# A change to a kernel

A Trainium2 kernel in raw Bass. Each change is traced through the code before it is run; then its result is given, and at the end why.

## The inputs

From the reference program:

~~~python
kernel_name = 'mk_gnn_resnorm_d2_gnn_r8_24be26'
~~~

The reference program's inputs, by name, type and shape:

~~~text
x: float32 [12500, 64]
src: int32 [212500]
dst: int32 [212500]
edge_attr_16: float32 [212500, 16]
L0_gnn_W1: float32 [144, 64]
L0_gnn_b1: float32 [64]
L0_gnn_W2: float32 [144, 64]
L0_gnn_b2: float32 [64]
L0_gnn_W3: float32 [144, 64]
L0_gnn_b3: float32 [64]
L1_gnn_W_edge: float32 [2, 64, 16]
L1_gnn_b_edge: float32 [2, 64]
L1_gnn_W_pre: float32 [2, 64, 192]
L1_gnn_b_pre: float32 [2, 64]
L1_gnn_W_post: float32 [2, 64, 1024]
L1_gnn_b_post: float32 [2, 64]
L1_gnn_W_lin: float32 [2, 64, 64]
L1_gnn_b_lin: float32 [2, 64]
L1_gnn_bn_gamma: float32 [2, 64]
L1_gnn_bn_beta: float32 [2, 64]
~~~

## The kernel

This version passes the check below. Parts that the changes do not touch are left out, as marked.

~~~python
from contextlib import ExitStack
import numpy as np
import concourse.bass as bass
from concourse import mybir
F32 = mybir.dt.float32
I32 = mybir.dt.int32
I16 = mybir.dt.int16
BF16 = mybir.dt.bfloat16
F16 = mybir.dt.float16
ALU = mybir.AluOpType
ACT = mybir.ActivationFunctionType
AX_X = mybir.AxisListType.X
N, E, D, FE = 12500, 212500, 64, 16
P = 128
# ... lines 15 to 17 left out
NG = -(-E // (GE * SLOTS)) * SLOTS
EP = NG * GE
CH = 512
NCH = -(-N // CH)
NP = NCH * CH
assert N + P <= NP
B = CH // P
BLOCKS = -(-N // P)
QUAD = 4
# ... lines 27 to 31 left out
KC = D + 3 * FE + 1
GC = 11
KINDS = "EPEP"
TURN = len(KINDS)
POS_P = [p for p in range(TURN) if KINDS[p] == "P"]
POS_E = [p for p in range(TURN) if KINDS[p] == "E"]
OF_E = slice(POS_E[0], None, 2)
OF_P = slice(POS_P[0], None, 2)
NQ = len(POS_E)
KT = 38
# ... lines 42 to 48 left out
WIN = 11
HI_A = 46
HI_B = BLOCKS - 2 * HI_A
SUB_B = 6
WX = 4
PARTS = 3 * D
# ... lines 55 to 59 left out
LAYERS = 2
def gate(eng):
    eng.nop(nofuse=True)
class Chip:
# ... lines 64 to 66 left out
    def scope(self, ctx):
# ... lines 68 to 70 left out
        sb = lambda name, shape, dt=F32: ctx.enter_context(nc.sbuf_tensor(name + tag, shape, dt))
        ps = lambda name, shape, dt=F32: ctx.enter_context(nc.psum_tensor(name + tag, shape, dt))
        sems = []
        def sem(name):
            sems.append(nc.alloc_semaphore(name + tag))
            return sems[-1]
# ... lines 77 to 92 left out
class WeightSteps:
# ... lines 94 to 120 left out
        self.parts = [(k, m, P if m < 2 or k == 0 else D) for k in range(3) for m in range(3)]
    def folded(self, n, rows):
        return self.p_fold[rows, n // 8, n % 8, :]
    def load(self, eng):
        for to, of in self.loads:
            eng.dma_start(to, of).then_inc(self.s_w, 16)
    def tensor(self, pe, ident):
# ... lines 128 to 131 left out
        pe.transpose(p_t[:, 3, :], self.wl[:, :], ident[0:D, 0:D]).then_inc(self.s_t, 1)
        pe.wait_ge(self.s_embed, 1)
        pe.wait_ge(self.s_one, 2)
        for n, (k, m, rows) in enumerate(self.parts):
# ... lines 136 to 147 left out
    def scalar(self, nc, act, own):
# ... lines 149 to 152 left out
        nc.scalar.copy(self.embed[0:D, :], p_t[:, 2, :]).then_inc(self.s_embed, 1)
# ... lines 154 to 158 left out
        for n, (k, m, rows) in enumerate(self.parts):
            to = lambda half: w.post[half, m, k * D:(k + 1) * D]
# ... lines 161 to 176 left out
def prepare(chip, x_pad, src_cols, dst_pad, dst_cols, heads, col_ends, col_heads, firsts, slot_heads, flags, parts,
# ... lines 178 to 182 left out
    with ExitStack() as ctx:
        sb, ps, sem = chip.scope(ctx)
# ... lines 185 to 189 left out
        first = sb("first", [P, NG], I32)
# ... lines 191 to 216 left out
        rows = sb("rows", [1, 2, NG], I32)
# ... lines 218 to 256 left out
        def _(sp):
# ... lines 258 to 262 left out
            sp.dma_start(rows[:, :, :], heads.rearrange("(a r) g -> a r g", a=1)).then_inc(s_rows, 16)
# ... lines 264 to 266 left out
            for n in range(PIECES):
                sp.wait_ge(s_low, n + 1)
                sp.dma_start(piece_rows(parts, n), chip.hs[:, n * PIECE:(n + 1) * PIECE, :]).then_inc(s_parts, 16)
# ... lines 270 to 295 left out
        def _(pool):
            iota = lambda out, pattern, base, step: pool.iota(out, pattern, base=base, channel_multiplier=step,
                                                              allow_small_or_imprecise_dtypes=True)
            pool.memset(chip.ident[:, :], 0.0).then_inc(s_zero, 1)
# ... lines 300 to 313 left out
        def _(v):
# ... lines 315 to 362 left out
            v.scalar_tensor_tensor(out=turns[:, 2, :], in0=turns[:, 0, :], scalar=1.0, in1=turns[:, 1, :],
                                   op0=ALU.add, op1=ALU.mult).then_inc(s_wins, 1)
# ... lines 365 to 455 left out
        def _(act):
# ... lines 457 to 459 left out
            act.dma_start(first[:, :], heads[0:1, :].broadcast_to([P, NG])).then_inc(s_nxt, 16)
            act.dma_start(nxt[:, :], dst_cols[1][:, 0:NG * G]).then_inc(s_nxt, 16)
            def highest(n):
                act.wait_ge(s_x[n % 2], 16 * (n // 2 + 1))
                nc.scalar.copy(piece(n, 0), xs[:, n % 2]).then_inc(s_high, 1)
            def middle(n):
                act.wait_ge(s_rest, n + 1)
                nc.scalar.copy(piece(n, 1), xs[:, n % 2]).then_inc(s_mid, 1)
# ... lines 468 to 493 left out
        before = load_entry(chip, eng, 1, entry, 0, NG * NP // P)
# ... lines 495 to 500 left out
        before = read(row + 1, 0, NGC * most)
# ... lines 502 to 504 left out
    both = eng.value_load(table[0:1, bass.ds(k + 1, 1)], min_val=0, max_val=(QUAD_BASE + 1) * QUADS)
# ... lines 506 to 514 left out
class DegreeSteps:
    def __init__(self, sb, sem, acc, rows):
        self.counts, self.rows = acc[KC - 1:KC, :], rows
        self.d = sb("degrees", [P, 8, NP // P])
        self.one = sb("one", [P, 1])
        self.s_cnt, self.s_in, self.s_max, self.s_log, self.s_rows, self.s_out = (
            sem(f"s_deg_{n}") for n in ("cnt", "in", "max", "log", "rows", "out"))
    def view(self, n):
        return self.rows[n].rearrange("(p r) -> p r", p=P)
    def scalar(self, nc, act):
        d = self.d
        act.dma_start(self.rows[0].rearrange("(a n) -> a n", a=1), self.counts).then_inc(self.s_cnt, 16)
# ... lines 527 to 547 left out
def conv_pass(chip, layer, table, src_cols, ea_cols, W, bias, out_rows, counted, degree_rows=None):
    nc = chip.nc
    acc, hs, adj = chip.acc, chip.hs, chip.adj
    first, last = layer == 0, layer == LAYERS
    hots = list(range(TURN)) if first else POS_P
    H = len(hots)
    nth = {pos: n for n, pos in enumerate(hots)}
    M = KC if first else D
    WINDOWS, BASE = (0 if first else 2), 4
    EM = NQ * GC
    SPLIT = 2 * HI_A * WIN
    BANK = HI_A * WIN
    EA = 3 * FE + 1
    WIDE = PARTS + EA + 1 if first else PARTS
    with ExitStack() as ctx:
        sb, ps, sem = chip.scope(ctx)
        idx = sb("idx", [P, len(POS_P), GC], I32)
        data = sb("data", [P, len(POS_P), GC, WIDE], BF16)
# ... lines 566 to 578 stand in the diff
        part_s = sb("part_s", [P, QUAD, D + 1])
        conv = sb("conv", [P, QUAD, D])
        far_low = sb("far_low", [P, P], F16)
        far_high = conv[:, :, :].rearrange("p b f -> p (b f)").bitcast(F16)[:, 0:BLOCKS * WX]
# ... lines 583 to 589 stand in the diff
        if first:
            ea = sb("ea", [P, 2, GC, FE])
            rare_ea = sb("rare_ea", [P, GC, FE])
            dense_ea = sb("dense_ea", [P, GC, EA + 1], BF16)
        p_count = ps("p_count", [P, 2, 2, CH])
        p_end = ps("p_end", [P, CH])
        p_z = ps("p_z", [P, CH])
        p_part = ps("p_part", [P, CH])
        p_node = ps("p_node", [P, CH])
        s_idx = [sem(f"s_idx{p}") for p in range(len(POS_P))]
        s_row = [sem(f"s_row{p}") for p in range(len(POS_P))]
        s_w = sem("s_w")
        s_pick = sem("s_pick")
        s_hs = sem("s_hs")
# ... lines 604 to 609 stand in the diff
        s_part_x = sem("s_part_x")
        s_added_x = sem("s_added_x")
        s_near = sem("s_near")
        s_idx_x = sem("s_idx_x")
        s_row_x = sem("s_row_x")
        s_ea_x = sem("s_ea_x")
# ... lines 616 to 624 left out
        s_z = sem("s_z")
        s_zs = sem("s_zs")
# ... lines 627 to 634 left out
        s_far_zs = sem("s_far_zs")
# ... lines 636 to 652 left out
        def seldom(eng, kind, body):
            total = eng.value_load(chip.rare[0:1, kind:kind + 1], min_val=0, max_val=NGC * BLOCKS * P)
            with eng.If(total > 0):
                with eng.Fori(0, KT) as k:
                    body(k)
        def further_windows_of(eng, body):
            seldom(eng, 0 if first else 1, lambda k: [repeats(
                eng, chip.cregs, WINDOWS, k * TURN + (pos + 1), lambda m, x, pos=pos: body(k, pos, m, x), NP // P)
                for pos in hots])
        def far_turns(eng, body):
            seldom(eng, 2, lambda k: [repeats(
                eng, chip.eregs, 0, k * NQ + (q + 1), lambda m, x, q=q: body(k, q, m, x), BLOCKS * P // WX + 1)
                for q in range(NQ)])
        done_with = lambda pos: [q for q, p in enumerate(POS_E) if p + 1 == pos]
        dense_before = lambda pos: sum(p + 1 < pos for p in POS_E)
        @block.sync
        def _(sp):
# ... lines 670 to 678 left out
            def bring(k, q):
                sp.wait_ge(s_z, k * NQ + (q + 1))
# ... lines 681 to 687 left out
            if first:
# ... lines 689 to 693 left out
            with sp.Fori(0, KT) as k:
                for pos in range(TURN):
                    if first:
# ... lines 697 to 699 left out
                    elif pos in POS_E:
                        bring(k, POS_E.index(pos))
                    if pos == POS_P[-1]:
                        finished_quads(sp, quads_of(sp, chip.quads, k - 1), store)
            finished_quads(sp, quads_of(sp, chip.quads, KT - 1), store)
            sp.wait_ge(s_out, 32 + 16 * QUADS)
        @block.gpsimd
        def _(pool):
            def further(k, pos, m, x):
                pool.wait_ge(s_idx_x, x)
                gate(pool)
                for j in range(GC):
                    pool.indirect_dma_start(
                        out=rare_data[:, j, 0:PARTS], out_offset=None, in_=table[:, :],
# ... lines 714 to 716 left out
            with pool.Fori(0, KT) as k:
                for p, pos in enumerate(POS_P):
                    pool.wait_ge(s_idx[p], k + 1)
                    pool.wait_ge(s_part, k * H + (nth[pos] + 1))
                    gate(pool)
                    for j in range(GC):
                        pool.indirect_dma_start(
                            out=data[:, p, j, 0:PARTS], out_offset=None, in_=table[:, :],
# ... lines 725 to 727 left out
        def _(pe):
            columns = lambda pos: slice(0, WIDE) if pos in POS_P else slice(PARTS, PARTS + EA)
            def rows_of_edges(pos, slot, j):
                return data[:, slot, j, :] if slot is not None else dense_ea[:, j, 0:EA]
            def products(pos, slot):
                par = nth[pos] % 2
                for j in range(GC):
                    mm = pe.matmul(p_part[:, columns(pos)], hot[:, par, j, :],
# ... lines 736 to 751 stand in the diff
                    if pos not in POS_P:
                        mm = pe.matmul(to(EA), rare_data[:, j, PARTS:PARTS + EA], rare_hot[:, j, :],
                                       start=(j == 0), stop=(j == GC - 1))
                        continue
                    with_ea = lambda start, stop: pe.matmul(to(M), rare_data[:, j, 2 * D:2 * D + M], rare_hot[:, j, :],
                                                            start=start, stop=stop)
                    if j < GC - 1:
                        with_ea(j == 0, False)
                    for part in range(2):
                        mm = pe.matmul(to(D), rare_data[:, j, part * D:(part + 1) * D], rare_hot[:, j, :],
                                       start=False, stop=False)
                return with_ea(False, True) if pos in POS_P else mm
# ... lines 764 to 770 left out
            def far(k, q, m, x):
                for i in range(GC):
                    pe.wait_ge(s_far_pair, x * GC + (i + 1 - GC))
                    gate(pe)
                    pe.matmul(p_count[:, 0, 0, 0:BLOCKS * WX], far_low[:, :], far_high,
                              start=(i == 0), stop=(i == GC - 1)).then_inc(s_far_count, 1)
                pe.wait_ge(s_far_adj, x)
                gate(pe)
                for hi in range(BLOCKS):
                    mm = pe.matmul(p_z[0:WX, 0:PARTS], far_adj[:, hi, :], hs[:, hi, :],
                                   start=(hi == 0), stop=(hi == BLOCKS - 1))
                mm.then_inc(s_far_z, 1)
# ... lines 783 to 796 stand in the diff
                gate(pe)
                by_feature(n).then_inc(s_by_feature, 1)
            def by_window(k, pos, slot):
                n = nth[pos]
# ... lines 801 to 807 stand in the diff
                for i in range(GC):
                    m = q * GC + i
                    if count and first:
                        pe.wait_ge(s_pair, k * EM + (m + 1))
                        pe.wait_ge(s_adj, k * EM + (m + 1))
# ... lines 813 to 820 left out
                        for a in range(2):
                            mm = pe.matmul(p_count[:, m % 2, a, 0:BANK], low_hot[:, q % 2, i, :],
                                           high_hot[:, m % 2, a * BANK:(a + 1) * BANK], start=True, stop=True)
                        mm.then_inc(s_count, 1)
                    if i == 0 and first:
# ... lines 826 to 828 left out
                    if i == 0 and not first:
                        pe.wait_ge(s_load[(q + 1) % 2], k * (8 * NQ) + 16 * ((q + 1) // 2 + 1 - q % 2))
                        gate(pe)
                    for hi in range(i * BLOCKS // GC, (i + 1) * BLOCKS // GC):
                        mm = pe.matmul(p_z[:, 0:PARTS], adj[:, (q + 1) % 2, hi, :], hs[:, hi, :],
# ... lines 834 to 836 left out
                mm.then_inc(s_z, 1)
            def scatter(k, q, added):
                pe.wait_ge(s_zs, k * NQ + (q + 1))
                pe.wait_ge(s_to_window, k * NQ + (q + 1))
                pe.wait_ge(s_dense_added, k * NQ + (q + 1))
# ... lines 842 to 850 stand in the diff
                    for m in range(3):
                        at = hs[:, bass.ds(n * QUAD + b, 1), m * D:(m + 1) * D].rearrange("p a f -> p (a f)")
                        mm = pe.matmul(p_z[0:D, b * P:(b + 1) * P], at, chip.identb[:, :], start=(m == 0), stop=(m == 2))
                mm.then_inc(s_turned, 1)
                pe.wait_ge(s_sums_in, n + 1)
                pe.wait_ge(s_part_s, n + 1)
                gate(pe)
                for b in range(QUAD):
                    mm = pe.matmul(p_part[:, b * (D + 1):(b + 1) * (D + 1)], sums[:, b * P:(b + 1) * P], wsum[:, :],
                                   start=True, stop=True)
                mm.then_inc(s_sums, 1)
# ... lines 862 to 864 left out
                for b in range(QUAD):
                    mm = pe.matmul(p_node[:, b * D:(b + 1) * D], h_t[:, b * P:(b + 1) * P], wa[:, :], start=True, stop=True)
                mm.then_inc(s_own, 1)
# ... lines 868 to 871 left out
            if not first:
# ... lines 873 to 875 left out
            with pe.Fori(0, KT) as k:
                for pos in range(TURN):
                    if pos in POS_P:
                        by_window(k, pos, POS_P.index(pos))
                        if pos == POS_P[-1]:
                            finished = quads_of(pe, chip.quads, k - 1)
                        for q in done_with(pos):
                            scatter(k, q, k * H + (nth[pos] + 1))
                        def banks_read():
                            pe.wait_ge(s_added, k * H + (nth[pos] + 2))
                            gate(pe)
                        if pos == POS_P[-1]:
                            turn(k, pos)
                            finished_quads(pe, finished, convolve, banks_read)
                    else:
                        if first:
                            by_window(k, pos, None)
                        between = {}
                        if pos - 1 in POS_P:
                            between[0 if first else 1] = lambda pos=pos: turn(k, pos - 1)
                        if first:
                            between[3] = lambda pos=pos: turn(k, pos)
                        dense(k, POS_E.index(pos), between=between)
            dense(KT, 0, count=False)
            scatter(KT, 0, KT * H + 1)
            pe.wait_ge(s_dense_added, KT * NQ + 2)
            gate(pe)
            finished_quads(pe, quads_of(pe, chip.quads, KT - 1), convolve)
        @block.scalar
        def _(act):
            if not first:
                nc.scalar.copy(p_end[:, 0:P], chip.ramp[:, :]).then_inc(s_ramp, 1)
            for p, pos in enumerate(POS_P):
                nc.scalar.copy(idx[:, p, :], chip.src[:, pos * GC:(pos + 1) * GC]).then_inc(s_idx[p], 1)
# ... lines 910 to 913 left out
            act.dma_start(wsum[KC - 1:KC, 0:D], bias.rearrange("(a f) -> a f", a=1)).then_inc(s_w, 16)
            nc.scalar.copy(wsum[:, D:], chip.ident[0:KC, KC - 1:KC]).then_inc(s_pick, 1)
            if degrees:
                degrees.scalar(nc, act)
            def evacuate(k, q):
                act.wait_ge(s_kept[q % 2], k * (8 * NQ) + (16 * (q // 2) + 16))
                for i in range(GC):
                    m = q * GC + i
                    act.wait_ge(s_count, k * EM + (m + 3))
                    to = adj[:, q % 2, 0:2 * HI_A, i * WIN:(i + 1) * WIN].rearrange("p (a h) w -> p a h w", a=2)
                    nc.scalar.copy(to, p_count[:, m % 2, :, 0:BANK].rearrange("p a (h w) -> p a h w", w=WIN))\
                      .then_inc(s_adj, 1)
            def keep(k, q):
                act.wait_ge(s_adj, k * EM + (q * GC + GC + 2))
                gate(act)
                act.wait_ge(s_adj_end, k * (2 * NQ) + (2 * q + 3))
                gate(act)
                act.dma_start(counted[bass.ds(k * NQ + q, 1)].rearrange("a p n -> (a p) n"),
                              adj[:, q % 2, :, :].rearrange("p h n -> p (h n)")).then_inc(s_kept[q % 2], 16)
            def copy_places(k, pos):
                n = nth[pos]
# ... lines 935 to 946 stand in the diff
                nc.scalar.copy(rare_idx[:, :], chip.src[:, bass.ds(k * (TURN * GC) + pos * GC, GC)]).then_inc(s_idx_x, 1)
            def far(k, q, m, x):
                act.wait_ge(s_far_count, x * GC)
# ... lines 950 to 956 stand in the diff
                nc.scalar.copy(sums[:, :], acc[0:KC, bass.ds(n * (QUAD * P), QUAD * P)]).then_inc(s_sums_in, 1)
                act.wait_ge(s_turned, n + 1)
                nc.scalar.copy(h_t[:, :], p_z[0:D, 0:QUAD * P]).then_inc(s_h_t, 1)
                act.wait_ge(s_sums, n + 2)
                act.wait_ge(s_conv, n + 1)
                nc.scalar.copy(part_s[:, :, :].rearrange("p b f -> p (b f)"), p_part[:, 0:QUAD * (D + 1)])\
                  .then_inc(s_part_s, 1)
            def nodes(k):
                def summed():
                    act.wait_ge(s_added, k * H + 1)
# ... lines 967 to 970 left out
            with act.Fori(0, KT) as k:
                for pos in range(TURN):
                    if pos in POS_P:
                        p = POS_P.index(pos)
                        act.wait_ge(s_row[p], k * (16 * GC) + 16 * GC)
# ... lines 976 to 993 stand in the diff
                    act.wait_ge(s, 16 + 16 * (NE // 2))
        @block.vector
        def _(v):
            def place_of(k, n):
                return k * TURN + (hots[n] + 2) if n < H else k * TURN + (TURN + hots[n - H] + 2)
            def build_hot(k, n):
                places = chip.place[:, bass.ds(place_of(k, n), 1), :].rearrange("p a j -> p (a j)")
                ramp = chip.ramp16[:, :] if first else p_end[:, 0:P]
# ... lines 1002 to 1008 left out
            def split_in_three(of, to, s, count):
                part = lambda m: to[:, :, m * FE:(m + 1) * FE]
                v.tensor_copy(part(0), of).then_inc(s, 1)
                v.wait_ge(s, count + 1)
                v.tensor_tensor(of, of, part(0), ALU.subtract).then_inc(s, 1)
                v.wait_ge(s, count + 2)
                v.tensor_copy(part(1), of).then_inc(s, 1)
                v.wait_ge(s, count + 3)
                v.tensor_tensor(part(2), of, part(1), ALU.subtract).then_inc(s, 1)
            def split_ea(k, n):
                b, pos = n % 2, hots[n % H]
                to = data[:, POS_P.index(pos), :, PARTS:] if pos in POS_P else dense_ea
                v.wait_ge(s_ea[b], k * (16 * TURN // 2) + 16 * (n // 2 + 1))
                split_in_three(ea[:, b], to, s_ea_step, k * (4 * TURN) + 4 * n)
            def table_free(k, n):
                v.wait_ge(s_part, k * H + (H + n - 1))
            def prepare_hot(k, n, begun=True):
                if begun:
                    table_free(k, n)
                if first:
                    split_ea(k, n)
                build_hot(k, n).then_inc(s_hot, 1)
# ... lines 1031 to 1036 stand in the diff
                n = nth[pos]
                base = begin_of(k, pos) if base is None else base
                rows, at = (slice(0, M), M) if pos in POS_P else (slice(D, KC), EA)
                to = acc[rows, window(base, 0)]
                v.wait_ge(s_by_feature, k * H + (n + 2))
                v.wait_ge(s_added, k * H + (n + 1))
                v.wait_ge(s_dense_added, k * NQ + (dense_before(pos + 1) + 1))
                v.tensor_tensor(to, to, p_node[0:at, 2 * P:3 * P], ALU.add).then_inc(s_added, 1)
            def further(k, pos, m, x):
                rows, at = (slice(0, M), M) if pos in POS_P else (slice(D, KC), EA)
                base = v.value_load(chip.cregs[0:1, BASE, bass.ds(k * TURN + (pos + 1), 1)], min_val=0, max_val=N)
                to = acc[rows, window(base, m)]
                if first:
                    v.wait_ge(s_ea_x, x * 16)
                    split_in_three(rare_ea[:, :, :], rare_data[:, :, PARTS:], s_ea_step_x, x * 4 - 4)
                v.tensor_copy(near[:, :].unsqueeze(1), chip.place[:, bass.ds(k * TURN + (pos + 2), 1), :]).then_inc(s_near, 1)
                v.wait_ge(s_near, x)
                if first:
# ... lines 1055 to 1057 left out
                v.tensor_tensor(to, to, p_part[0:at, 0:P], ALU.add).then_inc(s_added_x, 1)
                v.wait_ge(s_added_x, x + 1)
            def pair(k, q, i):
                m = q * GC + i
                if i == 0:
                    at = bass.ds(k * NQ + (q + 1), 1)
                    gate(v)
                    digits = chip.lo[:, at, :].rearrange("p a j -> p (a j)")
                    v.tensor_copy(code[:, q % 2, :].unsqueeze(1), chip.code[:, at, :]).then_inc(s_code, 1)
                    v.tensor_tensor(low_hot[:, q % 2], chip.ramp16[:, :].unsqueeze(1).broadcast_to([P, GC, P]),
                                    digits.unsqueeze(2).broadcast_to([P, GC, P]), ALU.is_equal)
                    v.wait_ge(s_code, k * NQ + (q + 1))
                v.wait_ge(s_count, k * EM + (m + 1))
                v.tensor_scalar(high_hot[:, m % 2, :], chip.iota16[:, :], code[:, q % 2, i:i + 1], None, ALU.is_equal)\
                 .then_inc(s_pair, 1)
            def evacuate_end(k, q, part):
                i, n = (0, SUB_B) if part == 0 else (SUB_B, GC - SUB_B)
                v.wait_ge(s_count, k * EM + (q * GC + i + n + 2))
                if part == 0:
                    v.wait_ge(s_kept[q % 2], k * (8 * NQ) + (16 * (q // 2) + 16))
                to = adj[:, q % 2, 2 * HI_A:, i * WIN:(i + n) * WIN].rearrange("p h (s w) -> p s h w", w=WIN)
                v.tensor_copy(to, p_end[:, 0:n * HI_B * WIN].rearrange("p (s h w) -> p s h w", s=n, w=WIN))\
                 .then_inc(s_adj_end, 1)
            def place_slots(k, q):
                v.tensor_scalar(to_window[:, :], chip.ramp[:, :], chip.slots[:, bass.ds(k * NQ + q, 1)], None,
                                ALU.is_equal).then_inc(s_to_window, 1)
            def finish_dense(k, q, added):
                base = v.value_load(chip.eregs[0:1, 2, bass.ds(k * NQ + q, 1)], min_val=0, max_val=N)
                to = lambda m: acc[0:D, window(base, m, WX)]
# ... lines 1087 to 1089 left out
                v.tensor_tensor(to(0), to(0), p_node[0:D, 0:P], ALU.add).then_inc(s_dense_added, 1)
            def far_windows(k, q, m, x):
                entry = k * NQ + (q + 1)
                base = v.value_load(chip.eregs[0:1, 2, bass.ds(entry, 1)], min_val=0, max_val=N)
                to = acc[0:D, window(base, m - 1, WX)]
# ... lines 1095 to 1097 left out
                v.tensor_scalar(col(0).unsqueeze(1), chip.place[:, bass.ds(k * TURN + (POS_E[q] + 2), 1), :],
                                chip.shifts[:, bass.ds((m - 1) >> 5, 1)],
                                chip.near_shifts[:, bass.ds((m - 1) & 31, 1)], ALU.add, ALU.add).then_inc(s_far, 1)
# ... lines 1101 to 1108 left out
                v.tensor_tensor(col(3), col(1), col(0), ALU.add).then_inc(s_far, 1)
# ... lines 1110 to 1112 left out
                v.tensor_scalar(col(4), col(4), -1.0, None, ALU.add).then_inc(s_far, 1)
                step(6)
                for i in range(GC):
# ... lines 1116 to 1118 left out
                    v.tensor_scalar(far_high, chip.iota16[:, 0:BLOCKS * WX], far[:, 4, i:i + 1], None,
                                    ALU.is_equal).then_inc(s_far_pair, 1)
                v.wait_ge(s_far_dense, x)
                v.tensor_tensor(to, to, p_node[0:D, 0:P], ALU.add).then_inc(s_far_added, 1)
                v.wait_ge(s_far_added, x + 1)
            def rows(n):
                to = out[:, bass.ds((n & 1) * QUAD, QUAD), :]
                part = lambda m: out[:, bass.ds((n & 1) * QUAD, QUAD), m * D:(m + 1) * D]
                own = p_node[:, 0:QUAD * D].rearrange("p (b f) -> p b f", b=QUAD)
# ... lines 1128 to 1133 left out
                if last:
                    v.wait_ge(s_step, n + 1)
                    gate(v)
                    v.tensor_tensor(to, conv[:, :, :], part_s[:, :, 0:D], ALU.add).then_inc(s_conv, 1)
                    v.wait_ge(s_conv, n + 2)
                    v.memset(scratch[:, 0:1], 0.0).then_inc(s_h, 1)
                    return
                v.wait_ge(s_step, n * 4 + 1)
                v.tensor_tensor(conv[:, :, :], conv[:, :, :], part_s[:, :, 0:D], ALU.add).then_inc(s_conv, 1)
                v.wait_ge(s_conv, n + 2)
                gate(v)
                v.tensor_scalar(part(0), conv[:, :, :], 0.0, None, ALU.max).then_inc(s_step, 1)
                v.wait_ge(s_step, n * 4 + 2)
                gate(v)
                v.scalar_tensor_tensor(out=conv[:, :, :], in0=conv[:, :, :], scalar=0.0, in1=part(0),
# ... lines 1149 to 1151 left out
                v.tensor_copy(part(1), conv[:, :, :]).then_inc(s_step, 1)
                v.wait_ge(s_step, n * 4 + 4)
                gate(v)
                v.tensor_tensor(part(2), conv[:, :, :], part(1), ALU.subtract).then_inc(s_h, 1)
            def nodes(finished):
                finished_quads(v, finished, rows)
                v.memset(scratch[:, 1:2], 0.0).then_inc(s_nodes, 1)
            begun = ((s_hot, H), (s_count, 2), (s_adj, 2), (s_adj_end, 1), (s_dense_added, 1), (s_added_x, 1),
                     (s_far_added, 1), (s_sums, 1), (s_part_s, 1), (s_conv, 1), (s_out, 32), (s_nodes, 1), (s_z, 1),
                     (s_kept[0], 16), (s_kept[1], 16), (s_load[1], 16), (s_part, H))
            for n, (s, count) in enumerate(begun):
                v.memset(scratch[:, n + 2:n + 3], 0.0).then_inc(s, count)
            if first:
                v.memset(data[:, :, :, WIDE - 2:], 1.0)
                v.memset(dense_ea[:, :, EA - 1:EA], 1.0)
                v.memset(rare_data[:, :, WIDE - 2:], 1.0)
                v.memset(adj[:, 1], 0.0)
# ... lines 1169 to 1174 stand in the diff
                prepare_hot(0, n, False)
            if first:
                for i in (0, 1):
                    pair(0, 0, i)
            v.memset(acc[0:M, :], 0.0).then_inc(s_added, 1)
            v.wait_ge(s_added, 1)
            if degrees:
                degrees.vector(v)
            further_windows_of(v, further)
            far_turns(v, far_windows)
# ... lines 1185 to 1193 stand in the diff
                        for q in done_with(pos):
                            finish_dense(k, q, k * H + (nth[pos] + 1))
                        if pos == POS_P[-1]:
                            finish(k, pos, begin)
                            nodes(finished)
                        if not first:
                            prepare_hot(k, nth[pos] + 2)
                    else:
                        q = POS_E.index(pos)
                        if first:
                            for i in range(2, GC):
                                pair(k, q, i)
                                if i == 2 and pos - 1 in POS_P:
                                    finish(k, pos - 1)
                                if i in (3, 7):
                                    table_free(k, nth[pos] + (1 if i == 3 else 2))
                                    split_ea(k, nth[pos] + (1 if i == 3 else 2))
                                if i in (4, 8):
                                    build_hot(k, nth[pos] + (1 if i == 4 else 2)).then_inc(s_hot, 1)
                                if i == 5:
                                    finish(k, pos)
                                    place_slots(k, q)
                                if i == SUB_B:
                                    evacuate_end(k, q, 0)
                            evacuate_end(k, q, 1)
                        else:
                            place_slots(k, q)
# ... lines 1221 to 1226 stand in the diff
    deep = max(lag for lag, _ in stages)
    start = deep + 2
    pairs = (NCH - start) // 2
    def turn(t):
        for lag, body in stages:
            if 0 <= t - lag < NCH:
# ... lines 1233 to 1242 left out
def reused(eng, sem, c):
    if not isinstance(c, int):
        eng.wait_ge(sem, c - 1)
    elif c >= 2:
# ... lines 1247 to 1250 left out
def spread(row, c, parts):
    return row[bass.ds(c * CH, CH)].rearrange("(a n) -> a n", a=1).broadcast_to([parts, CH])
# ... lines 1253 to 1256 left out
def residual_norm(chip, a, b_rows, out_rows, w=None, q_rows=None, a_rows=None):
# ... lines 1258 to 1260 left out
    with ExitStack() as ctx:
        sb, ps, sem = chip.scope(ctx)
# ... lines 1263 to 1343 left out
        def _(act):
# ... lines 1345 to 1354 left out
            def copy_x(c, i, n):
                act.wait_ge(s_turn, c + 1)
                reused(act, s_q, c)
                nc.scalar.copy(x_t[:, i, :], p_x[:, i, :]).then_inc(s_xt, 1)
# ... lines 1359 to 1366 left out
        def _(v):
# ... lines 1368 to 1381 left out
            def variance(n):
                v.wait_ge(s_sq, n + 1)
                v.tensor_reduce(var[:, n, :], sq[:, n % 2], AX_X, ALU.add).then_inc(s_var, 1)
# ... lines 1385 to 1394 left out
def pna_pass(chip, w, q_rows, src_cols, ea_blocks, flags, x_rows, node_rows):
    nc = chip.nc
    acc = chip.acc2
    with ExitStack() as ctx:
        sb, ps, sem = chip.scope(ctx)
# ... lines 1400 to 1407 left out
        scratch = sb("scratch", [1, 8])
# ... lines 1409 to 1412 left out
        part = ps("part", [P, 2, 2, P])
        chip.p_ramp = ps("p_ramp", [P, P])
# ... lines 1415 to 1429 left out
        s_part = sem("s_part")
# ... lines 1431 to 1456 left out
        s_z = sem("s_z")
# ... lines 1458 to 1516 left out
        def _(pe):
# ... lines 1518 to 1541 left out
            def sum_stage(e, slot, turn=None):
# ... lines 1543 to 1552 left out
                maxima(0, par).then_inc(s_part, 1)
# ... lines 1554 to 1613 left out
        def _(act):
# ... lines 1615 to 1622 left out
            def copy_back(e):
                act.wait_ge(s_back, e + 1)
                nc.scalar.copy(back[:, :, :].rearrange("p j f -> p (j f)"), p_back[:, :]).then_inc(s_bcopy, 1)
# ... lines 1626 to 1633 left out
            def of_nodes(n):
                act.wait_ge(s_x_turned, n + 1)
                nc.scalar.copy(x_t[low, :], p_x).then_inc(s_x_t, 1)
# ... lines 1637 to 1639 left out
                nc.scalar.copy(acc[high, 0, at_nodes(n)], p_x).then_inc(s_x_beside, 1)
# ... lines 1641 to 1644 left out
            nc.scalar.copy(chip.p_ramp[:, :], chip.ramp[:, :]).then_inc(s_ramp, 1)
# ... lines 1646 to 1652 left out
        def _(v):
            def make_t(k, r):
# ... lines 1655 to 1657 left out
                v.tensor_tensor(t3[:, r, :, 1, :], data[:, r, :, :],
                                p_feat[:, r % 2, :].rearrange("p (j f) -> p j f", j=G), ALU.add).then_inc(s_t, 1)
            def add(base, n, x):
                at = v.snap((base + n * P).with_bounds(min_val=0, max_val=NP - P))
                return v.tensor_tensor(acc[:, :, bass.ds(at, P)], acc[:, :, bass.ds(at, P)], part[:, x], ALU.add)
            def finish(e, par):
                base = load_entry(chip, v, 2, e, 0, N)
                v.wait_ge(s_part, e + 1)
                v.wait_ge(s_added, e + 1)
                add(base, 0, 0).then_inc(s_added, 1)
                def more(n, x):
# ... lines 1669 to 1674 left out
                    add(base, n, 1).then_inc(s_added_x, 1)
                    v.wait_ge(s_added_x, x + 1)
                further_windows(chip, v, e, more)
            def body(k, r, has_next):
# ... lines 1679 to 1685 left out
                v.tensor_tensor_scan(run[:, r % 2, :], reset[:, r, :], p_turn[:, :],
                                     run[:, (r + 1) % 2, GE - 1:GE], ALU.add, ALU.max).then_inc(s_run, 1)
# ... lines 1688 to 1693 left out
            def of_nodes(n):
# ... lines 1695 to 1698 left out
                v.scalar_tensor_tensor(out=moments[high, :], in0=rden[high, :], scalar=-1.0, in1=moments[high, :],
                                       op0=ALU.mult, op1=ALU.add).then_inc(s_var, 1)
# ... lines 1701 to 1706 left out
                v.tensor_tensor(own[low, :], scales[low, :], p_att, ALU.mult).then_inc(s_z, 1)
                v.wait_ge(s_z, n * 2 + 1)
                v.tensor_tensor(moments[low, :], moments[low, :], own[low, :], ALU.add).then_inc(s_z, 1)
                v.wait_ge(s_z, n * 2 + 2)
                gate(v)
                v.scalar_tensor_tensor(out=acc[low, 0, at_nodes(n)], in0=p_wide[low, :], scalar=w.post_bias[:, 0:1],
                                       in1=moments[low, :], op0=ALU.add, op1=ALU.add).then_inc(s_nodes, 1)
            v.memset(x_t[D:, :], 1.0).then_inc(s_ones, 1)
            v.memset(eps[:, :], EPS_STD).then_inc(s_ones, 1)
            for n, (s, count) in enumerate(((s_t, SLOTS), (s_bcopy, 1), (s_added_x, 1), (s_nodes, 1), (s_loads, 16))):
                v.memset(scratch[:, n:n + 1], 0.0).then_inc(s, count)
            v.memset(t3[:, SLOTS - 1], 0.0)
            v.memset(hot[:, 1], 0.0).then_inc(s_hot, 1)
            v.memset(scratch[:, 7:8], 0.0).then_inc(s_ready, 1)
# ... lines 1721 to 1727 left out
def batch_norm(chip, w, out_rows=None, out_chip=None, next_w=None, q_rows=None):
# ... lines 1729 to 1731 left out
    with ExitStack() as ctx:
        sb, ps, sem = chip.scope(ctx)
# ... lines 1734 to 1796 left out
        def _(v):
            v.memset(c[:, 5:6], EPS_BN)
            v.tensor_reduce(total[:, 0:1], x[:, 0:HALF], AX_X, ALU.add).then_inc(s_v, 1)
            v.wait_ge(s_v, 1)
            v.wait_ge(s_half, 1)
            v.tensor_tensor(c[:, 0:1], total[:, 0:1], total[:, 1:2], ALU.add).then_inc(s_v, 1)
# ... lines 1803 to 1809 left out
            v.scalar_tensor_tensor(out=shift[:, :], in0=scale[:, :], scalar=c[:, 1:2], in1=w.beta[:, :],
                                   op0=ALU.mult, op1=ALU.add).then_inc(s_scale, 1)
            def to_rows(c, i, n):
                v.wait_ge(s_turn, c + 1)
                if out_chip is None:
                    stored(v, s_out[i], c, n)
                    to = stage[:, i, :, :]
                else:
                    gate(v)
                    to = out_chip[:, bass.ds(c * B, B), :]
                v.tensor_copy(to, p_x[:, i, 0:B * D].rearrange("p (b f) -> p b f", b=B)).then_inc(s_stage, 1)
# ... lines 1821 to 1838 left out
def load_shared(chip, ws, kept):
    nc = chip.nc
    with ExitStack() as ctx:
        sb, ps, sem = chip.scope(ctx)
# ... lines 1843 to 1845 left out
        def _(sp):
            count = 0
            for w, held in zip(ws, kept.weights):
                for tile, rows in zip(w.tiles, held):
                    sp.dma_start(tile.ap(), rows).then_inc(s_kept, 16)
                    count += 16
            for tile, rows in ((chip.ends, kept.ends), (chip.regs, kept.regs)):
                sp.dma_start(tile[:, :, :], rows).then_inc(s_kept, 16)
# ... lines 1854 to 1868 left out
def gnn(nc, x_pad, src_cols, dst_pad, dst_cols, heads, col_ends, col_heads, firsts, slot_heads, ea_cols, ea_blocks,
        W1, b1, W2, b2, W3, b3, We, be, Wp, bp, Wo, bo, Wl, bl, bn_g, bn_b, out):
    chip = Chip(nc)
    flags = nc.dram_tensor("flags", [EP], BF16, kind="Internal").ap()
    rows = nc.dram_tensor("node_rows", [5, NP], F32, kind="Internal").ap()
    hs = [nc.dram_tensor(f"h{n}_parts", [HB * P, PARTS], BF16, kind="Internal").ap() for n in range(3)]
# ... lines 1875 to 1881 left out
        sb, ps, sem = chip.scope(ctx)
        chip.ramp = sb("ramp", [P, P])
        chip.shifts = sb("shifts", [P, NP // P])
        chip.ident = sb("ident", [P, P])
        chip.src = sb("src_near", [P, SRC_COLS], I16)
# ... lines 1887 to 1908 left out
        sb, ps, sem = chip.scope(ctx)
        chip.ends = sb("ends", [P, NG + 1, 2 * G], I16)
        chip.nodes = sb("nodes", [1, TURNS + 1], I32)
        chip.regs = sb("regs", [1, 3, NG + 1], I32)
# ... lines 1913 to 1929 left out
def kernel(**inputs):
# ... lines 1931 to 1944 left out
    cols = lambda a: _np.ascontiguousarray(a.reshape(-1, P).T)
# ... lines 1946 to 1972 left out
~~~

## The check

Each version is built for the chip and then run in the instruction-level simulator with its race detector on. The run must end, and the outputs must be finite and agree with the reference within bounds. A version can fail by a data race, a semaphore race, a deadlock, NaN or inf, wrong values, a read of memory that it has not written, or a refusal by the build. The simulator fills memory that was never written with NaN and refuses most reads of bytes that still belong to an earlier tile.

## Change 1, to the kernel above

~~~diff
--- before.py
+++ after.py
@@ -566,13 +566,14 @@
         rare_idx = sb("rare_idx", [P, GC], I32)
         rare_data = sb("rare_data", [P, GC, WIDE], BF16)
         rare_hot = sb("rare_hot", [P, GC, P], BF16)
-        by_place = sb("by_place", [P, WIDE])
+        by_place = sb("by_place", [P, KC])
         hot = sb("hot", [P, 2, GC, P], BF16)
         if first:
             low_hot = sb("low_hot", [P, 2, GC, P], F16)
             code = sb("code", [P, 2, GC])
             high_hot = sb("high_hot", [P, 2, BLOCKS * WIN], F16)
-        zs = sb("zs", [P, PARTS])
+        zs = sb("zs", [P, D])
+        far_zs = sb("far_zs", [P, PARTS])
         to_window = sb("to_window", [P, P])
         sums = sb("sums", [KC, QUAD * P])
         h_t = sb("h_t", [D, QUAD * P])
@@ -583,7 +584,7 @@
         out = sb("out", [P, 2 * QUAD, D], F32) if last else sb("out", [P, 2 * QUAD, PARTS], BF16)
         wa = sb("wa", [D, D])
         wsum = sb("wsum", [KC, D + 1])
-        scratch = sb("scratch", [1, 20])
+        scratch = sb("scratch", [1, 24])
         far = sb("far", [P, 6, GC])
         near = sb("near", [P, GC])
         far_adj = sb("far_adj", [P, BLOCKS, WX], BF16)
@@ -604,6 +605,7 @@
         s_hot = sem("s_hot")
         s_part = sem("s_part")
         s_by_place = sem("s_by_place")
+        s_by_sum = sem("s_by_sum")
         s_by_feature = sem("s_by_feature")
         s_added = sem("s_added")
         s_hot_x = sem("s_hot_x")
@@ -736,16 +738,9 @@
                                    rows_of_edges(pos, slot, j), start=(j == 0), stop=(j == GC - 1))
                 return mm
             def by_feature(n):
-                to = lambda rows: p_node[0:rows, 2 * P:3 * P]
                 if hots[n] not in POS_P:
-                    return pe.matmul(to(EA), by_place[:, PARTS:PARTS + EA], chip.ident[:, :], start=True, stop=True)
-                if first:
-                    pe.matmul(p_node[D:KC, 2 * P:3 * P], by_place[:, PARTS:PARTS + EA], chip.ident[:, :],
-                              start=True, stop=True)
-                for part in range(3):
-                    mm = pe.matmul(to(D), by_place[:, part * D:(part + 1) * D], chip.ident[:, :],
-                                   start=(part == 0), stop=(part == 2))
-                return mm
+                    return pe.matmul(p_node[0:EA, 2 * P:3 * P], by_place[:, D:], chip.ident[:, :], start=True, stop=True)
+                return pe.matmul(p_node[0:M, 2 * P:3 * P], by_place[:, 0:M], chip.ident[:, :], start=True, stop=True)
             def further_products(pos):
                 to = lambda rows: p_part[0:rows, 0:P]
                 for j in range(GC):
@@ -783,14 +778,17 @@
                 pe.wait_ge(s_far_zs, x)
                 gate(pe)
                 for n in range(3):
-                    mm = pe.matmul(p_node[0:D, 0:P], zs[0:WX, n * D:(n + 1) * D], chip.ident[0:WX, :],
+                    mm = pe.matmul(p_node[0:D, 0:P], far_zs[0:WX, n * D:(n + 1) * D], chip.ident[0:WX, :],
                                    start=(n == 0), stop=(n == 2))
                 mm.then_inc(s_far_dense, 1)
                 pe.wait_ge(s_far_added, x + 1)
                 gate(pe)
             def turn(k, pos):
                 n = nth[pos]
-                pe.wait_ge(s_by_place, k * H + (n + 2))
+                if first:
+                    pe.wait_ge(s_by_place, k * H + (n + 2))
+                if pos in POS_P:
+                    pe.wait_ge(s_by_sum, k * len(POS_P) + (POS_P.index(pos) + 2))
                 pe.wait_ge(s_added, k * H + (n + 1))
                 pe.wait_ge(s_dense_added, k * NQ + (dense_before(pos + 1) + 1))
                 pe.wait_ge(s_nodes, k + 1)
@@ -801,7 +799,9 @@
                 if slot is not None:
                     pe.wait_ge(s_row[slot], k * (16 * GC) + 16 * GC)
                 pe.wait_ge(s_hot, k * H + (H + n + 1))
-                pe.wait_ge(s_by_place, k * H + (n + 1))
+                if first:
+                    pe.wait_ge(s_by_place, k * H + (n + 1))
+                pe.wait_ge(s_by_sum, k * len(POS_P) + (sum(p < pos for p in POS_P) + 1))
                 gate(pe)
                 products(pos, slot).then_inc(s_part, 1)
             def dense(k, q, count=True, between={}):
@@ -842,9 +842,7 @@
                 pe.wait_ge(s_nodes, k + 1)
                 pe.wait_ge(s_added, added)
                 gate(pe)
-                for n in range(3):
-                    mm = pe.matmul(p_node[0:D, 0:P], zs[:, n * D:(n + 1) * D], to_window[:, :],
-                                   start=(n == 0), stop=(n == 2))
+                mm = pe.matmul(p_node[0:D, 0:P], zs[:, :], to_window[:, :], start=True, stop=True)
                 mm.then_inc(s_dense, 1)
             def convolve(n):
                 for b in range(QUAD):
@@ -935,12 +933,7 @@
                 act.wait_ge(s_part, k * H + (H + n + 1))
                 act.wait_ge(s_by_feature, k * H + (n + 1))
                 gate(act)
-                cols = slice(0, WIDE) if pos in POS_P else slice(PARTS, PARTS + EA)
-                nc.scalar.copy(by_place[:, cols], p_part[:, cols])\
-                  .then_inc(s_by_place, 1)
-            def copy_z(k, q):
-                act.wait_ge(s_z, k * NQ + (q + 2))
-                nc.scalar.copy(zs[:, :], p_z[:, 0:PARTS]).then_inc(s_zs, 1)
+                nc.scalar.copy(by_place[:, D:], p_part[:, PARTS:PARTS + EA]).then_inc(s_by_place, 1)
             def further(k, pos, m, x):
                 act.wait_ge(s_added_x, x)
                 gate(act)
@@ -950,7 +943,7 @@
                 nc.scalar.copy(far_adj[:, :, :], p_count[:, 0, 0, 0:BLOCKS * WX].rearrange("p (h w) -> p h w", w=WX))\
                   .then_inc(s_far_adj, 1)
                 act.wait_ge(s_far_z, x)
-                nc.scalar.copy(zs[0:WX, :], p_z[0:WX, 0:PARTS]).then_inc(s_far_zs, 1)
+                nc.scalar.copy(far_zs[0:WX, :], p_z[0:WX, 0:PARTS]).then_inc(s_far_zs, 1)
             def stage(n):
                 act.wait_ge(s_sums, n + 1)
                 gate(act)
@@ -976,18 +969,15 @@
                         gate(act)
                         nc.scalar.copy(idx[:, p, :], chip.src[:, bass.ds(k * (TURN * GC) + (TURN + pos) * GC, GC)])\
                           .then_inc(s_idx[p], 1)
-                        copy_places(k, pos)
+                        if first:
+                            copy_places(k, pos)
                         if pos == POS_P[-1]:
                             nodes(k)
-                    else:
+                    elif first:
                         q = POS_E.index(pos)
-                        if first:
-                            copy_places(k, pos)
-                            evacuate(k, q)
-                        copy_z(k, q)
-                        if first:
-                            keep(k, q)
-            copy_z(KT, 0)
+                        copy_places(k, pos)
+                        evacuate(k, q)
+                        keep(k, q)
             nodes(KT)
             if first:
                 for s in s_kept:
@@ -1031,6 +1021,16 @@
             def window(base, n, width=P):
                 at = v.snap((base + n * width).with_bounds(min_val=0, max_val=NP - P))
                 return bass.ds(at, P)
+            def parts(of):
+                return of.rearrange("p (m f) -> p f m", m=3)
+            def sum_z(k, q):
+                v.wait_ge(s_z, k * NQ + (q + 2))
+                v.tensor_reduce(zs[:, :], parts(p_z[:, 0:PARTS]), AX_X, ALU.add).then_inc(s_zs, 1)
+            def sum_places(k, pos):
+                n = nth[pos]
+                v.wait_ge(s_part, k * H + (H + n + 1))
+                v.wait_ge(s_by_feature, k * H + (n + 1))
+                v.tensor_reduce(by_place[:, 0:D], parts(p_part[:, 0:PARTS]), AX_X, ALU.add).then_inc(s_by_sum, 1)
             def begin_of(k, pos):
                 return v.value_load(chip.cregs[0:1, BASE, bass.ds(k * TURN + (pos + 1), 1)], min_val=0, max_val=N)
             def finish(k, pos, base=None):
@@ -1169,6 +1169,7 @@
                 v.memset(adj[:, 0, :, GC * WIN:], 0.0)
             v.memset(scratch[:, 0:1], 0.0).then_inc(s_by_feature, 1)
             v.memset(by_place[:, :], 0.0).then_inc(s_by_place, 1)
+            v.memset(scratch[:, 21:22], 0.0).then_inc(s_by_sum, 1)
             if not first:
                 v.wait_ge(s_ramp, 1)
             for n in range(1 if first else 2):
@@ -1185,9 +1186,13 @@
             with v.Fori(0, KT) as k:
                 for pos in range(TURN):
                     if pos in POS_P:
+                        for q in done_with(pos):
+                            sum_z(k, q)
                         if first:
-                            for i in (0, 1):
-                                pair(k, (pos + 1) // 2, i)
+                            pair(k, (pos + 1) // 2, 0)
+                        sum_places(k, pos)
+                        if first:
+                            pair(k, (pos + 1) // 2, 1)
                         if pos == POS_P[-1]:
                             begin = begin_of(k, pos)
                             finished = quads_of(v, chip.quads, k - 1)
@@ -1221,6 +1226,7 @@
                             if pos - 1 in POS_P:
                                 finish(k, pos - 1)
             place_slots(KT, 0)
+            sum_z(KT, 0)
             finish_dense(KT, 0, KT * H + 1)
             nodes(quads_of(v, chip.quads, KT - 1))
 def pipeline(eng, *stages):
~~~

### Trace

1. The hunks, in order.
   - `by_place` shrinks from WIDE to KC columns. `zs` shrinks to D, `far_zs` [P, 192] is new, and `scratch` grows to 24.
   - Semaphore `s_by_sum` is new.
   - `by_feature` becomes one fp32 matmul per position.
   - `far` reads `far_zs`.
   - `turn` and `by_window` wait on `s_by_place` only in the first layer, and also on `s_by_sum`.
   - `scatter` is one matmul over `zs`.
   - ACT `copy_places` now covers only `p_part[:, PARTS:PARTS + EA]`. `copy_z` is removed, and ACT far writes `far_zs`.
   - The ACT loop loses `copy_places` in later layers.
   - DVE gains `sum_z`, `sum_places`, a seed of `s_by_sum`, their calls, and `sum_z(KT, 0)`.

2. Shapes. KC = 64+48+1 = 113 and EA = 49, so `by_place[:, D:]` is 49 columns and matches the copy source 192:241. A P position in the first layer has M = 113: rows 0:64 are sums and 64:113 are edge features, the same rows the old matmuls wrote. An E position writes `p_node[0:49]`, and `finish` reads `at = EA`. In later layers M = 64. These agree.

3. Legality of the reduce. `parts` turns 192 columns into [P, 64, 3] with step 64 innermost, and AX_X adds the three parts into [P, 64] fp32. The Trainium skill's PSUM page lets VectorE read PSUM, and there is one PSUM input. The two matmul operands in `scatter` are fp32. The three parts were formerly added in PSUM; adding them on DVE in fp32 leaves the value within rounding.

4. Space. First layer: −516 −512 +768 +16 = −244 bytes per partition. Later layers: −316 −512 +768 +16 = −44. No growth.

5. `s_by_sum` counts. The seed gives 1, and each P position adds 1. `turn(0, 1)` wants 2, met by `sum_places(0, 1)`; `turn(0, 3)` wants 3. `by_window` at positions 0, 1, 2, 3 of trip 0 wants 1, 1, 2, 2. At k = 5 it wants 11, 11, 12, 12. At k = KT−1 = 37 the last turn wants 74+3 = 77 = 1+76. Each overwrite of `p_part` thus follows the previous DVE read.

6. `s_by_place` in the first layer. The memset gives 1 and ACT adds one per position, four a trip, as `k * H + (n + 2)` expects. In later layers only the memset increments it and no wait uses it. The memset of `by_place` precedes the `s_by_sum` seed on DVE's FIFO. The first `sum_places` waits on `s_part`, which PE raises only after seeing that seed.

7. Can `by_place` be overwritten while PE reads it? `sum_places` and `copy_places` both wait for `s_by_feature >= k * H + (n + 1)`. At (0, 1) in the first layer this is 2: the seed plus the E turn. Every earlier read has completed.

8. `s_zs` counts. `s_z` starts at 1. `dense(0, 0)` makes it 2, which `sum_z(0, 0)` awaits, and `s_zs` becomes 1, as `scatter(0, 0)` requires. `sum_z(0, 1)` waits for 3. The tail awaits 38*2+2 = 78, the count after `dense(KT, 0)`, and scatter wants 77 = 76+1. A new write of `zs` follows a later `dense`; TensorE completes matmuls in program order, so the preceding scatter has finished reading. The next write to `p_z` comes after a scatter that waited for the sum.

9. Does DVE block on work it supplies later? In the first layer `sum_z(k, q)` needs `dense(k, q)`. Its pairs i = 0, 1 are issued in the preceding P position or the prologue, and 2 to 10 in the E position. `finish(k, pos - 1)` at i = 2 and `finish(k, pos)` at i = 5 also precede it. `sum_places(k, 1)` needs `by_window`, whose hot table was built at i = 4. `scatter` then needs `s_zs`, `s_to_window` and older additions, all present. In later layers the hot tables are prepared two ahead, and `turn(k, 1)` inside `dense(k, 1)` uses `sum_places(k, 1)` from the previous position. No cycle appears.

10. Removing ACT waits in later layers: could `nodes(k)` read `acc` before `finish_dense(k, 0)` adds to it? Formerly `copy_places(k, 3)` awaited `by_feature(k, 1)`, which followed that addition. The rest of `summed` is left out. At the tail, however, old `copy_z(KT, 0)` never waited for `finish_dense(KT, 0)`, yet `nodes(KT)` needs it, so such a guard would have to sit in `summed` itself. The removed wait did not protect the tail. No printed failure follows here.

11. `far_zs` is written on `s_far_z` and read after `s_far_zs`; its rows 0:WX are exactly those read. The seeds of `begun` in `scratch` use columns 2:19, and 21:22 is in range.

12. Which engines now read `p_part` together? In the first layer at position 1, ACT runs:
    `act.wait_ge(s_part, k * H + (H + n + 1))`
    `nc.scalar.copy(by_place[:, D:], p_part[:, PARTS:PARTS + EA])`
    DVE runs:
    `v.wait_ge(s_part, k * H + (H + n + 1))`
    `v.tensor_reduce(by_place[:, 0:D], parts(p_part[:, 0:PARTS]), AX_X, ALU.add)`
    For k = 0, n = 1 both await `s_part >= 6` and `s_by_feature >= 2`. Neither awaits the other's `s_by_sum` or `s_by_place`.

13. Is there an indirect order? DVE does `pair(k, 1, 0)` first, but that only awaits `s_count`. ACT first awaits `s_row[p]` and copies `idx`, and `by_window` needed that same row count. After the matmul's increment both are free. `p_part` is [P, 512] fp32, exactly one 2 KiB bank, and both reads cover all 128 partitions, hence all four quadrants. The byte ranges 0:768 and 768:964 are disjoint, and so are the outputs in SBUF.

14. Do disjoint columns and read-only access excuse it? The Trainium skill's PSUM page says no: ScalarE reading and VectorE reading one bank × quadrant collide, disjoint columns included, and the chip does not arbitrate. The same unordered pair recurs at both P positions of all 38 trips. Formerly one ACT copy took the whole width, so no pair existed.

15. Weighing. Counts, shapes, buffer reuse and progress all close. The open place is the unordered ACT and DVE access to the `p_part` bank in the first layer; it is a bank conflict by the chip's rule, though a detector that needs a write in the pair would let it through. The forecast is a PSUM bank conflict, with real doubt about whether two reads are reported.

Verdict before the run: it fails with a data race (chance of passing: 47 in 100).

### Result

The version failed with a data race.

~~~text
PsumBankConflict: PSUM bank conflict (core 0): Activation READ(p_part_6) and the earlier DVE READ(p_part_6) both use PSUM bank 6, partitions 0-31, and nothing orders them: the earlier instruction is DVE instruction #177 and engine Activation is only synchronized with DVE instructions through #172.
Prior Instruction I-4778 : DVE TensorReduce wait:S[s_by_feature_6]>=R[DVE_tmp_4676] out=[dt.float32@by_place_6_set:[[113, 128], [1, 64]]] in=[dt.float32@p_part_6_set:[[512, 128], [1, 64], [64, 3]]] op=AluOpType.add axis=AxisListType.X  update:S[s_by_sum_6]++1
Current Instruction I-3512 : ACT TensorCopy out=[dt.float32@by_place_6_set+64:[[113, 128], [1, 49]]] in=[dt.float32@p_part_6_set+192:[[512, 128], [1, 49]]]  update:S[s_by_place_6]++1
~~~

## Trying a fix

Steps 12 to 14 found it: the DVE TensorReduce I-4778 and ACT copy I-3512 read `p_part_6` in PSUM bank 6 unordered; ACT knows DVE only through #172, not #177. A repair can order the two; a DVE wait on `s_by_place` in `sum_places` covers both P positions.

~~~diff
--- before.py
+++ after.py
@@ -1031,4 +1031,6 @@
                 v.wait_ge(s_part, k * H + (H + n + 1))
                 v.wait_ge(s_by_feature, k * H + (n + 1))
+                if first:
+                    v.wait_ge(s_by_place, k * H + (n + 2))
                 v.tensor_reduce(by_place[:, 0:D], parts(p_part[:, 0:PARTS]), AX_X, ALU.add).then_inc(s_by_sum, 1)
             def begin_of(k, pos):
~~~

The seed and n + 1 copies per trip make k * H + (n + 2) the count of this position's copy, so the reduce follows it. The next `by_window`, or `turn(k, 3)` ahead of `convolve`, waits for `s_by_sum` before another ACT read. ACT's copy needs no later DVE work: the preceding pairs and `evacuate_end` are already issued. Later increments of `s_by_place` follow the counted ones on ACT. The main risk is a hidden fault in later layers, where ACT lost waits and some guards are left out. Chance of passing: 84 in 100.

The patched version passed the check.

The run confirms that the wait closes the bank conflict and that nothing else fails, in later layers either; the patched version was not run on a chip. The patch cures the fault and gives up the overlap of the two reads, which the bank forbids. The forecast's "n + 1 copies per trip" is false: ACT copies H = 4 times in each earlier trip and n + 1 times in this one.

## Why change 1 failed

The deciding rule comes from the message and the Trainium skill's PSUM page: two engines may not use one bank × quadrant together, two reads included. Before the change a single ACT copy read the full width of `p_part`. A chip would be harmed if the reads overlap: that page measured ScalarE-read with VectorE-read raising the collision error, mostly with wrong data. This kernel on a chip: not run.

The trace in hindsight. The forecast was right, and by the real cause. Steps 12 to 14 decided it. Recounted, these numbers hold: −244 and −44 bytes, 77 for `s_by_sum`, `s_z` at 78, `s_zs` at 77. Step 13 is wrong in a detail: at a P position DVE runs `sum_z(k, q)` before the pair, and `pair` with i = 0 also awaits DVE's own `s_code`. Neither that wait nor the one on `s_z` orders the ACT copy against the reduce, so the conclusion stands. The result settles the doubt in step 15, "a detector that needs a write in the pair would let it through": this one reports two reads. Step 10 rested on left-out lines of `summed`. The patched version also omits `copy_places` and `copy_z` in later layers and passed the check, so no simulator fault came from there.

To carry over. When a PSUM evacuation by one engine is split so that ScalarE and VectorE each read part of it, check that a wait, or a chain of waits through another engine, orders the two reads whenever they share a bank and quadrant, even if the columns are disjoint and neither writes.
